# A change to a kernel

A Trainium2 kernel in raw Bass. Each change is traced through the code before it is run; then its result is given, and at the end why.

## The inputs

The reference program's inputs, by name, type and shape:

~~~text
x: float32 [8, 256, 256]
ctx_1024: float32 [8, 256, 256]
mask_SxS_bc0: bool [256, 256]
mask_BxSxS2_if1: int32 [8, 256, 256]
L0_xattn_Wq: float32 [256, 256]
L0_xattn_bq: float32 [256]
L0_xattn_Wk: float32 [256, 256]
L0_xattn_bk: float32 [256]
L0_xattn_Wv: float32 [256, 256]
L0_xattn_bv: float32 [256]
L0_xattn_gamma: float32 [256]
L0_xattn_beta: float32 [256]
L0_ffn_gate_w: float32 [8, 256]
L0_ffn_experts_gate_up: float32 [8, 704, 256]
L0_ffn_experts_down: float32 [8, 256, 352]
L0_ffn_shared_gate_w: float32 [704, 256]
L0_ffn_shared_up_w: float32 [704, 256]
L0_ffn_shared_down_w: float32 [256, 704]
L0_ffn_shared_expert_gate_w: float32 [1, 256]
L1_xattn_Wq: float32 [256, 256]
L1_xattn_Wk: float32 [256, 256]
L1_xattn_Wv: float32 [256, 256]
L1_xattn_hist_W: float32 [256, 512]
L1_xattn_hist_b: float32 [512]
L1_xattn_hist_ln_g: float32 [512]
L1_xattn_hist_ln_b: float32 [512]
L1_xattn_ctx_W1: float32 [512, 128]
L1_xattn_ctx_b1: float32 [128]
L1_xattn_ctx_W2: float32 [128, 1]
L1_xattn_ctx_b2: float32 [1]
L1_xattn_kg_W1: float32 [512, 256]
L1_xattn_kg_b1: float32 [256]
L1_xattn_kg_ln_g: float32 [256]
L1_xattn_kg_ln_b: float32 [256]
L1_xattn_kg_W2: float32 [256, 144]
L1_xattn_kg_b2: float32 [144]
L1_xattn_proj_W: float32 [256, 256]
L1_xattn_proj_b: float32 [256]
L1_ffn_Wg: float32 [256, 8]
L1_ffn_bg: float32 [8]
L1_ffn_W1: float32 [8, 256, 1024]
L1_ffn_b1: float32 [8, 1024]
L1_ffn_W2: float32 [8, 1024, 256]
L1_ffn_b2: float32 [8, 256]
L2_xattn_Wq: float32 [256, 256]
L2_xattn_bq: float32 [256]
L2_xattn_Wk: float32 [256, 256]
L2_xattn_bk: float32 [256]
L2_xattn_Wv: float32 [256, 256]
L2_xattn_bv: float32 [256]
L2_ffn_router_w0: float32 [256, 32]
L2_ffn_wg0: float32 [32, 256, 128]
L2_ffn_wu0: float32 [32, 256, 128]
L2_ffn_wd0: float32 [32, 128, 256]
L2_ffn_router_w1: float32 [256, 32]
L2_ffn_wg1: float32 [32, 256, 128]
L2_ffn_wu1: float32 [32, 256, 128]
L2_ffn_wd1: float32 [32, 128, 256]
L3_xattn_Wq: float32 [256, 256]
L3_xattn_bq: float32 [256]
L3_xattn_Wk: float32 [256, 256]
L3_xattn_bk: float32 [256]
L3_xattn_Wv: float32 [256, 256]
L3_xattn_bv: float32 [256]
L3_xattn_Wo: float32 [256, 256]
L3_xattn_bo: float32 [256]
L3_ffn_w_router: float32 [256, 32]
L3_ffn_w_gate: float32 [32, 256, 256]
L3_ffn_w_up: float32 [32, 256, 256]
L3_ffn_w_down: float32 [32, 256, 256]
~~~

## The kernel

This version passes the check below. Parts that the changes do not touch are left out, as marked.

~~~python
from contextlib import ExitStack
import concourse.bass as bass
from concourse import mybir
F32 = mybir.dt.float32
BF16 = mybir.dt.bfloat16
I32 = mybir.dt.int32
U32 = mybir.dt.uint32
U8 = mybir.dt.uint8
ALU = mybir.AluOpType
ACT = mybir.ActivationFunctionType
X = mybir.AxisListType.X
P = 128
B, SEQ, D = 8, 256, 256
TILES = B * SEQ // P
DC = D // P
QC = SEQ // P
HEADS, HD = 16, 16
GH = 4
# ... lines 19 to 24 left out
class Steps:
    def __init__(self, engine, semaphore):
        self.engine, self.semaphore, self.n = engine, semaphore, 0
    def done(self, instruction):
        instruction.then_inc(self.semaphore, 1)
        self.n = self.n + 1
        self.engine.wait_ge(self.semaphore, self.n)
class Core:
    def __init__(self, nc, whole):
        self.nc, self.whole = nc, whole
    def keep(self, name, shape, dtype=F32):
        return self.whole.enter_context(self.nc.sbuf_tensor(name, shape, dtype))
class Stage:
    def __init__(self, core, name):
        self.core, self.name, self.nc = core, name, core.nc
        self.stack = ExitStack()
# ... lines 41 to 48 left out
    def sb(self, name, shape, dtype=F32):
        return self.stack.enter_context(self.nc.sbuf_tensor(f"{self.name}_{name}", shape, dtype))
    def psum(self, name, shape, dtype=F32):
        return self.stack.enter_context(self.nc.psum_tensor(f"{self.name}_{name}", shape, dtype))
    def sem(self, name):
        self.sems.append(self.nc.alloc_semaphore(f"{self.name}_{name}"))
        return self.sems[-1]
# ... lines 56 to 59 left out
class RowNorm:
# ... lines 61 to 82 left out
    def scales(self, v, g):
# ... lines 84 to 86 left out
        v.scalar_tensor_tensor(self.shift[:, self.tiles(g)], self.mv[:, self.tiles(g), 0], -1.0,
                               self.rstd[:, self.tiles(g)], ALU.mult, ALU.mult).then_inc(self.scaled, 1)
    def row(self, act, t):
        act.wait_ge(self.scaled, t // self.group + 1)
        act.activation(self.xn[:, t, :], self.src[:, t, :], ACT.Identity, bias=self.shift[:, t:t + 1],
                       scale=self.rstd[:, t:t + 1]).then_inc(self.rows_ready, 1)
# ... lines 93 to 113 left out
def first_attention_stage(core, name, x, x_rows, xn, xnT, ctxT, w_dram, gain_bias, router_dram, logits, ident, ones, eps):
    W3 = 3 * DC * D
    GROUPS, GT = B // 2, 4
    with Stage(core, name) as s:
# ... lines 118 to 129 left out
        warm = s.sb("warm", [P, 2])
# ... lines 131 to 153 left out
        def bank_free(engine, norm, k):
            n = [m is norm and l == k for m, l in turns].index(True)
            if n:
                before, l = turns[n - 1]
                engine.wait_ge(before.columns_ready, l + 1)
# ... lines 159 to 267 left out
        def _(act):
# ... lines 269 to 296 left out
            for b in range(B + 2):
                if b < B:
# ... lines 299 to 301 left out
                    for qc in range(QC):
                        last = act.activation(probs[:, qc, :], ps_s[:, qc, :], ACT.Exp,
                                              bias=negmax[:, b % 2, qc:qc + 1], accum_out=total[:, b % 2, qc:qc + 1])
# ... lines 305 to 328 left out
        def _(v):
# ... lines 330 to 334 left out
            def place_value(b):
                v.wait_ge(v_projected, b + 1)
                if b >= 2:
                    v.wait_ge(mixed, b - 1)
                v.tensor_tensor(vv[:, b % 2, :, :], ps_v[:, :, :], bv[:, :].unsqueeze(1).to_broadcast([P, QC, D]),
                                ALU.add).then_inc(v_ready, 1)
# ... lines 341 to 351 left out
            def apply_post(g):
# ... lines 353 to 359 left out
                for t in range(GT * g, GT * (g + 1)):
                    v.scalar_tensor_tensor(x[:, t, :], row[:, t % GT, :], post.rstd[:, t:t + 1], x[:, t, :],
                                           ALU.mult, ALU.add).then_inc(summed, 1)
# ... lines 363 to 403 left out
class FirstRows:
# ... lines 405 to 413 left out
    def wait(self, engine, j):
        u = j % self.ahead
        engine.wait_ge(self.x_in[u], 16 * (self.past[u] + j // self.ahead + 1))
# ... lines 417 to 420 left out
def route_stage(core, name, lg, E, K, NT, tb, ones, xn, xn_dram, first, bias=None, capacity=None, factor=1.0,
                prefetch=None, late=None):
    NK, CH = TILES * K, 4
    with Stage(core, name) as s:
# ... lines 425 to 453 left out
            bias_sb = s.sb("bias", [P, E])
        block = s.block()
        @block.sync
        def _(sp):
            if bias is not None:
                sp.dma_start(bias_sb[:, :], bias.to_broadcast([P, E])).then_inc(bias_loaded, 16)
# ... lines 460 to 477 left out
        def _(act):
# ... lines 479 to 481 left out
            for c in range(NK // CH):
# ... lines 483 to 486 left out
                for n in range(0, CH, K):
                    last = act.activation(digits[:, c % 2, n:n + K, 1, :], tile_hot[:, c % 2, n:n + K, :], ACT.Copy,
                                          scale=float((CH * c + n) // K))
                last.then_inc(chunk_ready, 1)
        @block.tensor
        def _(pe):
            out = ps_tok[:, 0:2 * NT]
            pe.wait_ge(hot_ready, 1)
            flat = hot[:, :, :].rearrange("p t e -> p e t")
            pe.matmul(ps_all, tb.ones16[:, :], flat).then_inc(counted, 1)
            pe.matmul(ps_pos, tb.since[:, :], flat).then_inc(placed, 1)
# ... lines 498 to 505 left out
        def _(v):
# ... lines 507 to 518 left out
            v.tensor_tensor(ex[:, :, :], lg, over_e(top[:, :, 0]), ALU.subtract).then_inc(shifted, 1)
            v.tensor_tensor(ek[:, :, :], top[:, :, 0:K], top[:, :, 0:1].to_broadcast([P, TILES, K]),
                            ALU.subtract).then_inc(shifted, 1)
# ... lines 522 to 592 left out
            v.scalar_tensor_tensor(tb.token_of[:, 0:NT], ps_tok[:, NT:2 * NT], float(P), tokens[:, 0, :],
                                   ALU.mult, ALU.add).then_inc(token_ready, 1)
# ... lines 595 to 602 left out
def norm_route_stage(core, name, x, xn, xnT, router_dram, logits, ident, eps, prefetch):
    GT, PAIRS = 4, TILES // 2
    with Stage(core, name) as s:
        E = router_dram.shape[1] // DC
        router = s.sb("router", [P, DC, E])
        warm = s.sb("warm", [P, 1])
# ... lines 609 to 646 left out
def experts_stage(core, name, NT, rows, chunks, w_dram, tb, xn_dram, y_dram, ident, ones, biased=False, ahead=8,
# ... lines 648 to 652 left out
    with Stage(core, name) as s:
        w = s.sb("w", [P, ahead, W]) if early is None else early.w
        xg, xT = first.xg, s.sb("xT", [P, 2, DC, P])
        warm = s.sb("warm", [P, 1])
# ... lines 657 to 726 left out
        def _(act):
# ... lines 728 to 734 left out
            def nonlinear(j):
# ... lines 736 to 742 left out
                if biased:
                    for c in range(NF):
                        last = act.activation(h[:, p, c, :], ps_g[:, p, c * P:c * P + rows], ACT.Silu,
                                              bias=b1(u, c))
# ... lines 747 to 836 left out
def resident_experts_stage(core, name, NT, E, chunks, weights, slot, tb, first, xn_dram, y_dram, ident, ones,
# ... lines 838 to 843 left out
    with Stage(core, name) as s:
        xg, xT = first.xg, s.sb("xT", [P, 2, DC, P])
        warm = s.sb("warm", [P, 1])
# ... lines 847 to 944 left out
        def _(v):
# ... lines 946 to 956 left out
            def add_late(n):
# ... lines 958 to 962 left out
                v.scalar_tensor_tensor(late.x[:, t, :], late.rows[k][:, t, :], late.coef[:, n:n + 1], late.x[:, t, :],
                                       ALU.mult, ALU.add).then_inc(added, 1)
# ... lines 965 to 982 left out
def combine_norm_stage(core, name, K, tb, y_dram, x, xn, xnT, ident, eps, prefetch):
    GT, DEEP = 4, 8
    with Stage(core, name) as s:
        yg = s.sb("yg", [P, DEEP, K, D])
        warm = s.sb("warm", [P, 1])
# ... lines 988 to 1036 left out
def combine_store_stage(core, name, tb, y_dram, x, xn, out):
    GT = 4
    with Stage(core, name) as s:
# ... lines 1040 to 1050 left out
        def _(v):
            for g in range(TILES // GT):
# ... lines 1053 to 1055 left out
                for t in range(GT * g, GT * (g + 1)):
                    v.wait_ge(y_in[t], 16)
                    v.scalar_tensor_tensor(x[:, t, :], yg[:, t, :], tb.coef[:, t:t + 1], x[:, t, :],
                                           ALU.mult, ALU.add).then_inc(added, 1)
# ... lines 1060 to 1066 left out
def project_norm_stage(core, name, x, mixed, xn, xnT, w_dram, router_dram, logits, ident, eps):
    PAIRS, GT = TILES // 2, 4
    with Stage(core, name) as s:
        w, bias = s.sb("w", [P, DC * D]), s.sb("bias", [P, D])
# ... lines 1071 to 1073 left out
        warm = s.sb("warm", [P, 1])
# ... lines 1075 to 1082 left out
        def _(sp):
            sp.dma_start(bias[:, :], w_dram[0:1, DC * D:].to_broadcast([P, D])).then_inc(bias_loaded, 16)
# ... lines 1085 to 1087 left out
        def _(pool):
            pool.wait_ge(bias_loaded, 16)
            for k in range(PAIRS):
                pool.tensor_tensor(x[:, 2 * k:2 * k + 2, :], x[:, 2 * k:2 * k + 2, :],
                                   bias[:, :].unsqueeze(1).to_broadcast([P, 2, D]), ALU.add).then_inc(biased, 1)
# ... lines 1093 to 1161 left out
PLAIN, MASKED = range(2)
HALF = HEADS // 2
PIECES = 3
PRODUCTS = ((0, 0), (1, 0), (2, 0), (0, 1), (1, 1), (0, 2))
STACK = len(PRODUCTS) * HD
RUNS = tuple((HD * sum(range(n + 1, PIECES + 1)), n) for n in range(PIECES, 0, -1))
SLOTS = 4
LOOPS = 2 * B // SLOTS
VW = LANE
class HeadInputs:
    def __init__(self, s, w_dram, ctxT=None, mask=None, mask_type=I32):
        self.w_dram, self.ctxT, self.mask = w_dram, ctxT, mask
        WB = 3 * DC * D
# ... lines 1175 to 1179 left out
    def load_mask(self, sp, b):
        sp.dma_start(self.mask_in[:, :, :].rearrange("p a n -> p (a n)"), self.mask[b * P:(b + 1) * P, :])\
            .then_inc(self.mask_loaded, 16)
# ... lines 1183 to 1185 left out
    def load_first(self, sp):
# ... lines 1187 to 1192 left out
        if self.mask is not None:
            self.load_mask(sp, 0)
def split_heads_stage(core, name, mode, xnT, inputs, dst, ident, ident16, ones):
    WB = 3 * DC * D
    ROUNDS = 2 * B
    masking = mode == MASKED
    stack_dmas = 2 * len(PRODUCTS)
    with Stage(core, name) as s:
        w, bv, ctx, ctx_loaded = inputs.w, inputs.bv, inputs.ctx, inputs.ctx_loaded
# ... lines 1202 to 1208 stand in the diff
        negmax, max_rest = s.sb("negmax", [P, HALF * QC]), s.sb("max_rest", [P, HALF * QC])
        max_pieces = s.sb("max_pieces", [P, P], BF16)
# ... lines 1211 to 1223 stand in the diff
        pieces_ready, scored, maxed, max_split, max_turned, rows_ready = (
            s.sem(n) for n in ("pieces_ready", "scored", "maxed", "max_split", "max_turned", "rows_ready"))
        stacked, max_placed = ([s.sem(f"{n}{r}") for r in range(SLOTS)] for n in ("stacked", "max_placed"))
        scoredT, exped, mixed, mixedT_ready, turned_back, taken, own = (
            s.sem(n) for n in ("scoredT", "exped", "mixed", "mixedT_ready", "turned_back", "taken", "own"))
        if masking:
            mask_in, mask_loaded = inputs.mask_in, inputs.mask_loaded
            mask_add = s.sb("mask_add", [P, 2, 2, QC * SEQ], BF16)
            masked = s.sb("masked", [P, 2, QC, SEQ])
            mask_ready, maskT_ready = s.sem("mask_ready"), s.sem("maskT_ready")
        block = s.block()
# ... lines 1235 to 1243 stand in the diff
                .then_inc(split_steps, 1)
            engine.wait_ge(split_steps, 3 * u + 2)
            engine.sem_inc(qk_free, 1)
            engine.tensor_copy(flat(got[:, 1, :, :]), flat(rest[:, :, :])).then_inc(split_steps, 1)
            engine.wait_ge(split_steps, 3 * u + 3)
            engine.tensor_tensor(flat(got[:, 2, :, :]), flat(rest[:, :, :]), flat(got[:, 1, :, :]),
                                 ALU.subtract).then_inc(pieces_ready, 1)
        SPLIT_BY_DVE = 2
        def fill_queries(engine, u):
            r = u % SLOTS
            engine.wait_ge(pieces_ready, u + 1)
# ... lines 1255 to 1268 stand in the diff
            def context(b):
# ... lines 1270 to 1283 stand in the diff
                if u + 3 < ROUNDS:
                    fill_queries(sp, u + 3)
                    fill_keys(sp, u + 3)
                if masking and u % 2 == 0 and u // 2 + 2 < B:
                    sp.wait_ge(maskT_ready, u // 2 + 2)
                    inputs.load_mask(sp, u // 2 + 2)
        @block.gpsimd
        def _(pool):
            pool.memset(vv[:, :, :, :, HD + 1:VW], 0.0)
            pool.memset(vv[:, :, :, :, HD:HD + 1], 1.0)
            pool.memset(max_pieces[:, PIECES * HALF * QC:], 0.0).then_inc(constants, 1)
            for u in range(SPLIT_BY_DVE, ROUNDS):
                split(pool, u)
        @block.tensor
        def _(pe):
            pe.wait_ge(w_loaded, 16)
            def project_query_key(u):
                b, p = divmod(u, 2)
                pe.wait_ge(ctx_loaded[b % 2], 16 * (b // 2 + 1))
                if u > 0:
                    pe.wait_ge(qk_taken, u)
                for c in range(DC):
                    pe.matmul(ps_qk[:, 0:SEQ], wq[:, c, p * P:(p + 1) * P], xnT[:, c, b * SEQ:(b + 1) * SEQ],
# ... lines 1307 to 1310 left out
                last.then_inc(projected, 1)
# ... lines 1312 to 1323 left out
            def score(u, h):
                n, r = HALF * u + h, u % SLOTS
                out = ps_m[:, h % 2, :]
                if h == 0:
                    pe.wait_ge(stacked[r], 16 * stack_dmas * (u // SLOTS + 1))
# ... lines 1329 to 1334 left out
            def turn_max(u):
                pe.wait_ge(max_split, u + 1)
                pe.wait_ge(v_placed, min(max(u + 2, 3), ROUNDS))
                pe.transpose(ps_r, max_pieces[:, :], ident16[:, :]).then_inc(max_turned, 1)
            def scoreT(u, h):
                n, r, b = HALF * u + h, u % SLOTS, u // 2
                out = ps_e[:, h % 2, :]
                if h == 0:
                    pe.wait_ge(rows_set, min(u // 2, 1) + 1)
                    pe.wait_ge(max_placed[r], 16 * (u // SLOTS + 1))
                    if masking:
                        pe.wait_ge(maskT_ready, b + 1)
# ... lines 1347 to 1386 left out
            for u in range(ROUNDS):
                if u + 4 < ROUNDS:
                    project_query_key(u + 4)
                for h in range(HALF):
                    scoreT(u, h)
                    if u + 2 < ROUNDS:
# ... lines 1393 to 1395 left out
                    if h == 2 and u + 1 < ROUNDS:
# ... lines 1397 to 1401 left out
                if u + 3 < ROUNDS:
                    project_value(u + 3, u + 2)
            mix(ROUNDS - 1, 1)
            turn_back(ROUNDS - 1)
        @block.scalar
        def _(act):
            act.activation(warm[:, :], ones[:, 0:1], ACT.Exp)
            def constant_rows(r0, r1):
                act.activation(stackK[STACK:STACK + PIECES, r0:r1, :, :].rearrange("a r j n -> a (r j n)"),
                               ones[STACK:STACK + PIECES, 0:1].to_broadcast([PIECES, (r1 - r0) * HALF * SEQ]),
                               ACT.Copy, scale=-1.0 if masking else 1.0).then_inc(rows_set, 1)
# ... lines 1413 to 1418 stand in the diff
                    act.wait_ge(turned_back, u)
                act.copy(mixedT[:, :], ps_o[:, :]).then_inc(mixedT_ready, 1)
            def place_max(u):
                r = u % SLOTS
                act.wait_ge(rows_ready, u + 1)
# ... lines 1424 to 1431 stand in the diff
            for u in range(ROUNDS):
                for h in range(HALF):
                    act.wait_ge(scoredT, HALF * u + h + 1)
# ... lines 1435 to 1440 stand in the diff
                        copy_max(u + 1)
                    if h == 3 and u + 1 < ROUNDS:
                        place_max(u + 1)
            copy_mixed(ROUNDS - 1)
        @block.vector
        def _(v):
# ... lines 1447 to 1461 stand in the diff
                if u == 0:
                    v.wait_ge(constants, 1)
                if u >= SLOTS:
                    v.wait_ge(mixed, 2 * (u - SLOTS) + 2)
                for tc in range(QC):
                    last = v.tensor_tensor(vv[:, r, tc, :, 0:HD],
                                           ps_v[:, tc * P:(tc + 1) * P].rearrange("p (j d) -> p j d", d=HD),
                                           bv[:, p * P:(p + 1) * P].rearrange("p (j d) -> p j d", d=HD), ALU.add)
                last.then_inc(v_placed, 1)
            def make_mask(which, b, ready):
                v.tensor_scalar(mask_add[:, which, b % 2, :], mask_in[:, which, :], 0.0, NEG_BIG,
                                ALU.is_equal, ALU.mult).then_inc(ready, 1)
            def masked_max(u, h):
# ... lines 1475 to 1480 left out
                for qc in range(QC):
                    m = QC * h + qc
                    last = v.tensor_tensor_reduce(out=masked[:, h % 2, qc, :],
                                                  in0=ps_m[:, h % 2, qc * SEQ:(qc + 1) * SEQ],
                                                  in1=mask_add[:, 0, b % 2, qc * SEQ:(qc + 1) * SEQ], scale=1.0,
# ... lines 1486 to 1488 left out
            def row_max(u, h):
                if masking:
                    return masked_max(u, h)
                v.wait_ge(scored, HALF * u + h + 1)
                v.tensor_reduce(negmax[:, QC * h:QC * (h + 1)],
                                ps_m[:, h % 2, :].rearrange("p (k n) -> p k n", k=QC), X,
                                ALU.max, negate=True).then_inc(maxed, 1)
            def split_max(u):
# ... lines 1497 to 1500 left out
                steps.done(v.tensor_tensor(max_rest[:, :], negmax[:, :], max_piece[0], ALU.subtract))
                steps.done(v.tensor_copy(max_piece[1], max_rest[:, :]))
                v.tensor_tensor(max_piece[2], max_rest[:, :], max_piece[1], ALU.subtract).then_inc(max_split, 1)
            def finish(u):
                b, p = divmod(u, 2)
                v.wait_ge(turned_back, u + 1)
                for n in range(2):
                    out = ps_b[:, n * SEQ:(n + 1) * SEQ].rearrange("p (q j d) -> p q j d", q=QC, j=GH)
                    last = v.reciprocal(inv[:, :, n * GH:(n + 1) * GH], out[:, :, :, HD])
                steps.done(last)
                for n in range(2):
                    out = ps_b[:, n * SEQ:(n + 1) * SEQ].rearrange("p (q j d) -> p q j d", q=QC, j=GH)
                    last = v.tensor_tensor(mixed_sb[:, :, n * GH:(n + 1) * GH, :], out[:, :, :, 0:HD],
                                           inv[:, :, n * GH:(n + 1) * GH].unsqueeze(3).to_broadcast([P, QC, GH, HD]),
                                           ALU.mult)
# ... lines 1516 to 1518 left out
                got = mixed_sb[:, :, :, :].rearrange("p q j d -> p q (j d)")
                if masking:
                    v.tensor_tensor(to, to, got, ALU.add)
                else:
                    v.tensor_copy(to, got)
            if masking:
# ... lines 1525 to 1551 stand in the diff
                    if masking and h == 2 and u % 2 == 0 and u // 2 + 1 < B:
                        make_mask(1, u // 2 + 1, maskT_ready)
                    if masking and h == 2 and u % 2 == 1 and (u + 3) // 2 < B:
                        v.wait_ge(mask_loaded, 16 * ((u + 3) // 2 + 1))
                        make_mask(0, (u + 3) // 2, mask_ready)
                    if h == 5 and u > 0:
                        finish(u - 1)
            finish(ROUNDS - 1)
def conv_heads_stage(core, name, xnT, inputs, dst, ident, ident16, ones, kernels):
    WB = 3 * DC * D
    ALL = SLOTS * HALF
    stack_dmas = 2 * len(PRODUCTS)
    def at(i, r):
        return i + r // SLOTS, r % SLOTS
    with Stage(core, name) as s:
        w, w_loaded, ctx, ctx_loaded = inputs.w, inputs.w_loaded, inputs.ctx, inputs.ctx_loaded
# ... lines 1568 to 1574 stand in the diff
        shifts, band = s.sb("shifts", [P, TAPS, P + 2]), s.sb("band", [P, 2, TAPS, P + 2])
        taps = s.sb("taps", [P, 2, HALF, TAPS * TAPS])
        sT = s.sb("sT", [P, 2, QC, SEQ + 2])
        mixes = s.sb("mixes", [P, 2, QC, SEQ])
        probs, probsT = s.sb("probs", [P, 2, QC, SEQ]), s.sb("probsT", [P, HALF, QC * SEQ])
# ... lines 1580 to 1582 left out
        mixed_sb = s.sb("mixed_sb", [P, QC, HALF, HD])
        warm = s.sb("warm", [P, 1])
        ps_s, ps_c, ps_t = (s.psum(n, [P, 2, 512]) for n in ("ps_s", "ps_c", "ps_t"))
        ps_p, ps_o = s.psum("ps_p", [P, 512]), s.psum("ps_o", [P, 512])
        sp_passed, split_steps = s.sem("sp_passed"), s.sem("split_steps")
        projected, v_projected, qk_taken, v_placed, pieces_ready = (
            s.sem(n) for n in ("projected", "v_projected", "qk_taken", "v_placed", "pieces_ready"))
# ... lines 1590 to 1595 left out
        stacked = [s.sem(f"stacked{r}") for r in range(SLOTS)]
        block = s.block()
        def heads(i, r, lags):
            for h in range(HALF):
                for lag, step in lags:
                    H = HALF * r + h - lag
                    if not (isinstance(i, int) and ALL * i + H < 0):
                        step(i + H // ALL, H % ALL)
                yield h
        @block.sync
        def _(sp):
            for b in range(2):
# ... lines 1608 to 1614 stand in the diff
                if not (isinstance(i, int) and u < SLOTS):
# ... lines 1616 to 1623 stand in the diff
                passed()
                sp.dma_start(ctx[:, (r // 2 + 1) % 2, :, :], xnT[:, :, dyn(b, SEQ)])\
                    .then_inc(ctx_loaded[(r // 2 + 1) % 2], 16)
            def sequence(i, r, more):
                stack(i, r)
# ... lines 1629 to 1636 stand in the diff
                sequence(i, 2, True)
            sequence(LOOPS - 1, 0, True)
            sequence(LOOPS - 1, 2, False)
        @block.tensor
        def _(pe):
# ... lines 1642 to 1644 left out
            def project_query_key(i, r):
# ... lines 1646 to 1648 left out
                if not (isinstance(i, int) and u < 5):
                    pe.wait_ge(taken, u - 4)
                for n, weights in enumerate((wq, wk)):
# ... lines 1652 to 1654 left out
                last.then_inc(projected, 1)
            def project_value(i, r):
                b, p = 2 * i + r // 2, r % 2
                pe.wait_ge(ctx_loaded[(r // 2) % 2], 16 * (i + 1))
                pe.wait_ge(qk_taken, SLOTS * i + r + 1)
# ... lines 1660 to 1665 left out
            def score(i, H):
                r, h, n = H // HALF, H % HALF, ALL * i + H
                if h == 0:
                    pe.wait_ge(stacked[r], 16 * stack_dmas * (i + 1))
# ... lines 1670 to 1750 left out
        def _(act):
# ... lines 1752 to 1754 left out
            def place_values(i, r):
# ... lines 1756 to 1759 left out
                act.copy(vv[:, r, :, :, 0:HD], ps_p[:, 0:QC * P].rearrange("p (t j d) -> p t j d", t=QC, d=HD))\
                    .then_inc(v_placed, 1)
            def exponential(i, H):
# ... lines 1763 to 1765 left out
                for qc in range(QC):
                    last = act.activation(probs[:, h % 2, qc, :], mixes[:, h % 2, qc, :], ACT.Exp,
                                          bias=least[:, h % 2, qc:qc + 1], scale=-1.0)
# ... lines 1769 to 1774 left out
            def copy_mixed(i, r):
                u = SLOTS * i + r
                act.wait_ge(mixed, 2 * u + 4)
                if not (isinstance(i, int) and u == 0):
                    act.wait_ge(turned_back, u)
                act.copy(mixedT[:, :], ps_o[:, :]).then_inc(mixedT_ready, 1)
            def loop(i, projections):
                for r in range(SLOTS):
                    for h in heads(i, r, ((0, exponential), (1, copy_turned))):
                        if h == 2 and not (isinstance(i, int) and SLOTS * i + r == 0):
# ... lines 1785 to 1792 stand in the diff
            loop(LOOPS - 1, 1)
            copy_turned(LOOPS - 1, ALL - 1)
            copy_mixed(LOOPS - 1, SLOTS - 1)
        @block.gpsimd
        def _(pool):
            pool.memset(vv[:, :, :, :, HD + 1:VW], 0.0)
            pool.memset(vv[:, :, :, :, HD:HD + 1], 1.0)
# ... lines 1800 to 1807 left out
            with pool.Fori(0, LOOPS) as i:
                for r in range(SLOTS):
# ... lines 1810 to 1815 left out
                    for h in range(HALF):
                        pool.wait_ge(convolved, HALF * u + h + 1)
                        pool.sem_inc(band_free, 1)
                        for dq in range(TAPS):
                            last = pool.tensor_scalar(band[:, h % 2, dq, :], shifts[:, 0, :],
                                                      taps[:, r % 2, h, dq * TAPS:dq * TAPS + 1], None, ALU.mult)
                        last.then_inc(band_begun, 1)
        @block.vector
        def _(v):
# ... lines 1825 to 1827 left out
            v.tensor_scalar(keepT[:, :, :].rearrange("p k n -> p (k n)"), mask_in[:, 1, :], -1.0, 1.0,
                            ALU.mult, ALU.add).then_inc(own, 1)
            v.tensor_scalar(mask_add[:, :, :].rearrange("p k n -> p (k n)"), mask_in[:, 0, :], -NEG_BIG, None, ALU.mult)\
# ... lines 1831 to 1835 left out
            def split(i, r, part):
                u, p = SLOTS * i + r, r % 2
                flat = lambda t: t.rearrange("p a n -> p (a n)")
                if part == 0:
                    v.wait_ge(projected, u + 1)
                    v.tensor_scalar(qk[:, 0, :], ps_p[:, 0:SEQ], w[:, WB + p:WB + p + 1], -HD ** -0.5,
                                    ALU.add, ALU.mult)
                    v.tensor_scalar(qk[:, 1, :], ps_p[:, SEQ:], w[:, WB + DC + p:WB + DC + p + 1], None,
# ... lines 1844 to 1862 stand in the diff
                v.wait_ge(scored, n + 1)
                v.wait_ge(convolved, n + 1)
                v.tensor_tensor(sT[:, h % 2, :, 1:SEQ + 1], ps_s[:, h % 2, :].rearrange("p (k n) -> p k n", k=QC),
                                keepT[:, :, :], ALU.mult).then_inc(masked, 1)
                if h == 7 and not (isinstance(i, int) and n < HALF):
                    finish(i + (H // HALF - 1) // SLOTS, (H // HALF - 1) % SLOTS)
            def widen_band(i, H):
                r, h, n = H // HALF, H % HALF, ALL * i + H
                v.wait_ge(band_begun, n + 1)
                for d in range(1, TAPS):
                    for dq in range(TAPS):
                        out, tap = band[:, h % 2, dq, :], dq * TAPS + d
                        last = v.scalar_tensor_tensor(out, shifts[:, d, :], taps[:, r % 2, h, tap:tap + 1], out,
                                                      ALU.mult, ALU.add)
# ... lines 1877 to 1879 left out
            def row_max(i, H):
                h, n = H % HALF, ALL * i + H
                v.wait_ge(convolved, n + 3)
                v.wait_ge(exped, n + 1)
                v.sem_inc(rows_passed, 1)
                for qc in range(QC):
                    last = v.tensor_tensor_reduce(out=mixes[:, h % 2, qc, :], in0=ps_c[:, h % 2, qc * SEQ:(qc + 1) * SEQ],
                                                  in1=mask_add[:, qc, :], scale=1.0, scalar=-NEG_BIG,
                                                  op0=ALU.add, op1=ALU.min, accum_out=least[:, h % 2, qc:qc + 1])
                last.then_inc(maxed, 1)
# ... lines 1890 to 1922 left out
def shared_kernels_stage(core, name, xnT, gate_logit, w_dram, x, ctxT, a, ident, ones, eps, tb, kernels):
# ... lines 1924 to 1927 left out
    CC = C // P
# ... lines 1929 to 1933 left out
    with Stage(core, name) as s:
# ... lines 1935 to 2124 left out
        def _(act):
# ... lines 2126 to 2138 left out
            def first_layer(k):
# ... lines 2140 to 2142 left out
                act.activation(a1[:, k % 2, :], ps_c[:, 0:2 * P], ACT.Gelu, bias=b1).then_inc(a1_ready, 1)
            def tail(slot):
# ... lines 2145 to 2147 left out
                elif slot == S_KG:
                    act.wait_ge(relay, KG_VAR)
                    act.activation(k_work[:, 0:1], k_mv[:, 1:2], ACT.Sqrt, bias=eps[0:B, :]).then_inc(relay, 1)
# ... lines 2151 to 2156 left out
            for slot in range(SLOT_N):
# ... lines 2158 to 2161 left out
                if slot == B:
                    act.wait_ge(aggregated, 1)
                    act.activation(std[:, :], mv[:, :, 1], ACT.Sqrt, bias=eps).then_inc(std_ready, 1)
# ... lines 2165 to 2170 left out
        def _(v):
# ... lines 2172 to 2196 left out
            def normalise(k):
                for t in (2 * k, 2 * k + 1):
                    if t >= 4:
                        v.wait_ge(gelued, t - 3)
                    v.scalar_tensor_tensor(row[:, t % 4, :], z[:, t, :], mv[:, t, 0:1], gb[:, 0, :],
                                           ALU.subtract, ALU.mult).then_inc(centred, 1)
                for t in (2 * k, 2 * k + 1):
                    v.wait_ge(centred, t + 1)
                    v.scalar_tensor_tensor(row[:, t % 4, :], row[:, t % 4, :], rstd[:, t:t + 1], gb[:, 1, :],
                                           ALU.mult, ALU.add).then_inc(normed, 1)
# ... lines 2207 to 2216 left out
            def tail(slot):
                if slot == S_COLUMNS - 1:
# ... lines 2219 to 2225 left out
                    v.tensor_tensor(pool_w[:, :, :], pool_w[:, :, :],
                                    pool_n[:, 2, :].unsqueeze(2).to_broadcast([1, B, SEQ]), ALU.mult).then_inc(relay, 1)
# ... lines 2228 to 2237 left out
                elif slot == S_TURN:
                    v.wait_ge(relay, POOLED_TURNED)
                    got = ps_a[:, 1, :].rearrange("p (c g l) -> p c g l", c=CC, g=GH)
# ... lines 2241 to 2256 left out
                elif slot == S_TAPS:
# ... lines 2258 to 2265 left out
                    v.tensor_tensor(taps[:, :, :], taps[:, :, :], over_taps(2), ALU.mult).then_inc(relay, 1)
# ... lines 2267 to 2301 left out
def build(nc, ins, outs, stages=99):
    i = ins
    with ExitStack() as whole:
# ... lines 2305 to 2353 left out
        with Stage(core, "layer1") as layer1:
# ... lines 2355 to 2357 left out
            inputs = HeadInputs(layer1, i["heads1"], mask=i["mask1"], mask_type=U8)
# ... lines 2359 to 2363 left out
        with Stage(core, "rows1") as rows:
            first = FirstRows(rows, ahead=4)
            route_stage(core, "route1", logits[:, :, 0:8], 8, 1, NT, tb, ones, xn, xn_dram, first,
                        bias=i["router_bias1"])
            experts_stage(core, "experts1", NT, P, [P] * 8, i["experts1"], tb, xn_dram, y_dram, ident, ones,
                          biased=True, ahead=4, first=first)
        with Stage(core, "layer2") as layer2:
            inputs = HeadInputs(layer2, i["heads2"], i["ctxT"], i["mask2"])
# ... lines 2372 to 2390 left out
        with Stage(core, "layer3") as layer3:
            inputs = HeadInputs(layer3, i["heads3"], i["ctxT"])
# ... lines 2393 to 2424 left out
        E, _, F = gate.shape
# ... lines 2426 to 2433 left out
    I = g("L0_ffn_experts_down").shape[2]
# ... lines 2435 to 2487 left out
~~~

## The check

Each version is built for the chip and then run in the instruction-level simulator with its race detector on. The run must end, and the outputs must be finite and agree with the reference within bounds. A version can fail by a data race, a semaphore race, a deadlock, NaN or inf, wrong values, a read of memory that it has not written, or a refusal by the build. The simulator fills memory that was never written with NaN and refuses most reads of bytes that still belong to an earlier tile. The race detector takes semaphore waits and drains, with what follows from them, as order. Queue order serves between TensorE's matmuls and transposes, except in the row-tile case below; on another engine it does not order a compute instruction's write after an earlier compute instruction's read, whatever the distance. It also counts as data races, when nothing orders them, two engines on one PSUM bank and 32-partition quadrant, reads included; two matmuls from different row tiles of one tiling mode into one bank and quadrant; and two Pool instructions in which different Q7 cores both read or both write the same 16 partitions, the cores being counted from each operand's start partition. A wait on an engine's compute instruction covers its earlier compute instructions. Most reads of SBUF or PSUM bytes last written under another tensor's name are refused, padding included.

## Change 1, to the kernel above

~~~diff
--- before.py
+++ after.py
@@ -1202,7 +1202,7 @@
         w_loaded, bv_loaded = inputs.w_loaded, inputs.bv_loaded
         wq, wk, wv = (w[:, n * DC * D:(n + 1) * DC * D].rearrange("p (c n) -> p c n", c=DC) for n in range(3))
         qk, rest = s.sb("qk", [P, 2, SEQ]), s.sb("rest", [P, 2, SEQ])
-        pieces = s.sb("pieces", [P, 2, PIECES, 2, SEQ], BF16)
+        pieces = s.sb("pieces", [P, SLOTS, PIECES, 2, SEQ], BF16)
         stackQ, stackK = (s.sb(n, [P, SLOTS, HALF, SEQ], BF16) for n in ("stackQ", "stackK"))
         vv = s.sb("v", [P, SLOTS, QC, HALF, VW])
         probsT = s.sb("probsT", [P, HALF, QC * SEQ])
@@ -1211,13 +1211,14 @@
         max_rows = s.sb("max_rows", [PIECES * HALF * QC, P], BF16)
         mixedT = s.sb("mixedT", [P, QC * SEQ])
         inv, mixed_sb = s.sb("inv", [P, QC, HALF]), s.sb("mixed_sb", [P, QC, HALF, HD])
-        warm = s.sb("warm", [P, 1])
+        warm, scaled_bias = s.sb("warm", [P, 1]), s.sb("scaled_bias", [P, DC])
         max_piece = [max_pieces[:, n * HALF * QC:(n + 1) * HALF * QC] for n in range(PIECES)]
         ps_m, ps_e = s.psum("ps_m", [P, 2, 512]), s.psum("ps_e", [P, 2, 512])
         ps_qk, ps_o, ps_b = (s.psum(n, [P, 512]) for n in ("ps_qk", "ps_o", "ps_b"))
         ps_vr = s.psum("ps_vr", [P, 512])
         ps_v, ps_r = ps_vr[:, 0:QC * P], ps_vr[:, QC * P:QC * P + P // 2].bitcast(BF16)
-        split_steps, qk_free, rows_set = (s.sem(n) for n in ("split_steps", "qk_free", "rows_set"))
+        split_steps, qk_free, rows_set, bias_scaled = (
+            s.sem(n) for n in ("split_steps", "qk_free", "rows_set", "bias_scaled"))
         constants = s.sem("constants")
         projected, v_projected, qk_taken, v_placed = (s.sem(n) for n in
                                                       ("projected", "v_projected", "qk_taken", "v_placed"))
@@ -1235,9 +1236,9 @@
         flat = lambda t: t.rearrange("p a n -> p (a n)")
         def split(engine, u):
             engine.wait_ge(qk_taken, u + 1)
-            if u > 1:
-                engine.wait_ge(stacked[(u - 2) % SLOTS], 16 * stack_dmas * ((u - 2) // SLOTS + 1))
-            got = pieces[:, u % 2]
+            if u >= SLOTS:
+                engine.wait_ge(stacked[u % SLOTS], 16 * stack_dmas * (u // SLOTS))
+            got = pieces[:, u % SLOTS]
             engine.tensor_copy(flat(got[:, 0, :, :]), flat(qk[:, :, :])).then_inc(split_steps, 1)
             engine.wait_ge(split_steps, 3 * u + 1)
             engine.tensor_tensor(flat(rest[:, :, :]), flat(qk[:, :, :]), flat(got[:, 0, :, :]), ALU.subtract)\
@@ -1255,14 +1256,14 @@
             if u >= SLOTS:
                 engine.wait_ge(scoredT, HALF * (u - SLOTS + 1))
             for n, (a, _) in enumerate(PRODUCTS):
-                engine.dma_start(stackQ[n * HD:(n + 1) * HD, r, :, :], pieces[:, u % 2, a, 0, :]).then_inc(stacked[r], 16)
+                engine.dma_start(stackQ[n * HD:(n + 1) * HD, r, :, :], pieces[:, r, a, 0, :]).then_inc(stacked[r], 16)
         def fill_keys(engine, u):
             r = u % SLOTS
             engine.wait_ge(pieces_ready, u + 1)
             if u >= SLOTS:
                 engine.wait_ge(scoredT, HALF * (u - SLOTS + 1))
             for n, (_, a) in enumerate(PRODUCTS):
-                engine.dma_start(stackK[n * HD:(n + 1) * HD, r, :, :], pieces[:, u % 2, a, 1, :]).then_inc(stacked[r], 16)
+                engine.dma_start(stackK[n * HD:(n + 1) * HD, r, :, :], pieces[:, r, a, 1, :]).then_inc(stacked[r], 16)
         BY_BOTH = 2
         @block.sync
         def _(sp):
@@ -1270,14 +1271,14 @@
                 sp.wait_ge(v_projected, 2 * (b - 2) + 2)
                 inputs.load_context(sp, b)
             for u in range(3):
-                if u == 2:
-                    context(2)
                 fill_queries(sp, u)
                 if u >= BY_BOTH:
                     fill_keys(sp, u)
-            if masking:
-                sp.wait_ge(maskT_ready, 1)
-                inputs.load_mask(sp, 1)
+                if u == 0:
+                    context(2)
+                if u == 1 and masking:
+                    sp.wait_ge(maskT_ready, 1)
+                    inputs.load_mask(sp, 1)
             for u in range(ROUNDS):
                 if u % 2 and (u + 5) // 2 < B:
                     context((u + 5) // 2)
@@ -1413,6 +1414,17 @@
             def copy_max(u):
                 act.wait_ge(max_turned, u + 1)
                 act.copy(max_rows[:, :], ps_r[0:PIECES * HALF * QC, :]).then_inc(rows_ready, 1)
+            def take_query_key(u):
+                p = u % 2
+                act.wait_ge(projected, u + 1)
+                if u == 0:
+                    act.wait_ge(bias_scaled, 1)
+                else:
+                    act.wait_ge(qk_free, u)
+                act.activation(qk[:, 0, :], ps_qk[:, 0:SEQ], ACT.Identity, bias=scaled_bias[:, p:p + 1],
+                               scale=HD ** -0.5)
+                act.activation(qk[:, 1, :], ps_qk[:, SEQ:], ACT.Identity, bias=w[:, WB + DC + p:WB + DC + p + 1])\
+                    .then_inc(qk_taken, 1)
             def copy_mixed(u):
                 act.wait_ge(mixed, 2 * u + 2)
                 if u > 0:
@@ -1424,8 +1436,12 @@
                 act.dma_start(stackQ[STACK:STACK + PIECES, r, :, :].rearrange("a j (q n) -> a (j q) n", q=QC),
                               max_rows[:, :]).then_inc(max_placed[r], 16)
             constant_rows(0, SLOTS // 2)
-            for u in range(BY_BOTH):
-                fill_keys(act, u)
+            take_query_key(0)
+            take_query_key(1)
+            fill_keys(act, 0)
+            take_query_key(2)
+            fill_keys(act, 1)
+            take_query_key(3)
             constant_rows(SLOTS // 2, SLOTS)
             copy_max(0)
             place_max(0)
@@ -1435,6 +1451,8 @@
                     if u > 0:
                         act.wait_ge(mixed, 2 * (u - 1) + h // GH + 1)
                     act.activation(probsT[:, h, :], ps_e[:, h % 2, :], ACT.Exp).then_inc(exped, 1)
+                    if h == 0 and u + 4 < ROUNDS:
+                        take_query_key(u + 4)
                     if h == 1 and u > 0:
                         copy_mixed(u - 1)
                     if h == 2 and u + 1 < ROUNDS:
@@ -1447,15 +1465,7 @@
             steps = Steps(v, own)
             v.wait_ge(w_loaded, 16)
             v.wait_ge(bv_loaded, 16)
-            def take_query_key(u):
-                p = u % 2
-                v.wait_ge(projected, u + 1)
-                if u > 0:
-                    v.wait_ge(qk_free, u)
-                v.tensor_scalar(qk[:, 0, :], ps_qk[:, 0:SEQ], w[:, WB + p:WB + p + 1], HD ** -0.5,
-                                ALU.add, ALU.mult)
-                v.tensor_scalar(qk[:, 1, :], ps_qk[:, SEQ:], w[:, WB + DC + p:WB + DC + p + 1], None,
-                                ALU.add).then_inc(qk_taken, 1)
+            v.tensor_scalar(scaled_bias[:, :], w[:, WB:WB + DC], HD ** -0.5, None, ALU.mult).then_inc(bias_scaled, 1)
             def place_value(u):
                 r, p = u % SLOTS, u % 2
                 v.wait_ge(v_projected, u + 1)
@@ -1525,27 +1535,23 @@
                 v.wait_ge(mask_loaded, 16)
                 make_mask(0, 0, mask_ready)
                 make_mask(1, 0, maskT_ready)
-            for u in range(4):
-                take_query_key(u)
-                if u < SPLIT_BY_DVE:
-                    split(v, u)
-                if u > 0:
-                    place_value(u - 1)
+            for u in range(SPLIT_BY_DVE):
+                split(v, u)
+            for u in range(3):
+                place_value(u)
             for h in range(HALF):
                 row_max(0, h)
             split_max(0)
+            for h in range(HALF):
+                row_max(1, h)
             if masking:
                 v.wait_ge(mask_loaded, 32)
                 make_mask(0, 1, mask_ready)
-            for h in range(HALF):
-                row_max(1, h)
             for u in range(ROUNDS):
                 if 0 < u and u + 2 < ROUNDS:
                     place_value(u + 2)
                 if u + 1 < ROUNDS:
                     split_max(u + 1)
-                if u + 4 < ROUNDS:
-                    take_query_key(u + 4)
                 for h in range(HALF):
                     if u + 2 < ROUNDS:
                         row_max(u + 2, h)
@@ -1568,7 +1574,7 @@
         mask_in, masks_loaded = inputs.mask_in, inputs.mask_loaded
         wq, wk, wv = (w[:, n * DC * D:(n + 1) * DC * D].rearrange("p (c n) -> p c n", c=DC) for n in range(3))
         qk, rest = s.sb("qk", [P, 2, SEQ]), s.sb("rest", [P, 2, SEQ])
-        pieces = s.sb("pieces", [P, PIECES, 2, SEQ], BF16)
+        pieces = s.sb("pieces", [P, SLOTS, PIECES, 2, SEQ], BF16)
         stackQ, stackK = (s.sb(n, [STACK, SLOTS, HALF, SEQ], BF16) for n in ("stackQ", "stackK"))
         vv = s.sb("v", [P, SLOTS, QC, HALF, VW])
         keepT, mask_add = s.sb("keepT", [P, QC, SEQ]), s.sb("mask_add", [P, QC, SEQ])
@@ -1608,7 +1614,7 @@
                 sp.dma_start(ctx[:, b, :, :], xnT[:, :, b * SEQ:(b + 1) * SEQ]).then_inc(ctx_loaded[b], 16)
             def passed():
                 sp.sem_inc(sp_passed, 1)
-            def stack(i, r):
+            def stack(i, r, keys=True):
                 u = SLOTS * i + r
                 sp.wait_ge(pieces_ready, u + 1)
                 passed()
@@ -1616,8 +1622,10 @@
                     sp.wait_ge(scored, HALF * (u - SLOTS + 1))
                     passed()
                 for n, (a, b) in enumerate(PRODUCTS):
-                    sp.dma_start(stackQ[n * HD:(n + 1) * HD, r, :, :], pieces[:, a, 0, :]).then_inc(stacked[r], 16)
-                    sp.dma_start(stackK[n * HD:(n + 1) * HD, r, :, :], pieces[:, b, 1, :]).then_inc(stacked[r], 16)
+                    sp.dma_start(stackQ[n * HD:(n + 1) * HD, r, :, :], pieces[:, r, a, 0, :]).then_inc(stacked[r], 16)
+                    if keys:
+                        sp.dma_start(stackK[n * HD:(n + 1) * HD, r, :, :], pieces[:, r, b, 1, :])\
+                            .then_inc(stacked[r], 16)
             def context(i, r):
                 b = 2 * i + r // 2 + 1
                 sp.wait_ge(v_projected, 2 * (b - 1))
@@ -1629,8 +1637,8 @@
                 if more:
                     context(i, r)
                 stack(i, r + 1)
-            stack(0, 0)
-            stack(0, 1)
+            stack(0, 0, keys=False)
+            stack(0, 1, keys=False)
             sequence(0, 2, True)
             with sp.Fori(1, LOOPS - 1) as i:
                 sequence(i, 0, True)
@@ -1785,8 +1793,14 @@
                             copy_mixed(*at(i, r - 1))
                         if h == 3 and r < projections:
                             place_values(*at(i, r + 3))
+            def fill_keys(r):
+                act.wait_ge(pieces_ready, r + 1)
+                for n, (_, a) in enumerate(PRODUCTS):
+                    act.dma_start(stackK[n * HD:(n + 1) * HD, r, :, :], pieces[:, r, a, 1, :]).then_inc(stacked[r], 16)
             for r in range(3):
                 place_values(0, r)
+                if r < 2:
+                    fill_keys(r)
             loop(0, SLOTS)
             with act.Fori(1, LOOPS - 1) as i:
                 loop(i, SLOTS)
@@ -1844,19 +1858,19 @@
                                     ALU.add).then_inc(qk_taken, 1)
                 elif part == 1:
                     v.wait_ge(qk_taken, u + 1)
-                    if not (isinstance(i, int) and u == 0):
-                        v.wait_ge(stacked[(r - 1) % SLOTS], 16 * stack_dmas * (i + (r - 1) // SLOTS + 1))
-                    v.tensor_copy(flat(pieces[:, 0, :, :]), flat(qk[:, :, :])).then_inc(split_steps, 1)
+                    if not (isinstance(i, int) and u < SLOTS):
+                        v.wait_ge(stacked[r], 16 * stack_dmas * i)
+                    v.tensor_copy(flat(pieces[:, r, 0, :, :]), flat(qk[:, :, :])).then_inc(split_steps, 1)
                 elif part == 2:
                     v.wait_ge(split_steps, 3 * u + 1)
-                    v.tensor_tensor(flat(rest[:, :, :]), flat(qk[:, :, :]), flat(pieces[:, 0, :, :]), ALU.subtract)\
+                    v.tensor_tensor(flat(rest[:, :, :]), flat(qk[:, :, :]), flat(pieces[:, r, 0, :, :]), ALU.subtract)\
                         .then_inc(split_steps, 1)
                 elif part == 3:
                     v.wait_ge(split_steps, 3 * u + 2)
-                    v.tensor_copy(flat(pieces[:, 1, :, :]), flat(rest[:, :, :])).then_inc(split_steps, 1)
+                    v.tensor_copy(flat(pieces[:, r, 1, :, :]), flat(rest[:, :, :])).then_inc(split_steps, 1)
                 elif part == 4:
                     v.wait_ge(split_steps, 3 * u + 3)
-                    v.tensor_tensor(flat(pieces[:, 2, :, :]), flat(rest[:, :, :]), flat(pieces[:, 1, :, :]),
+                    v.tensor_tensor(flat(pieces[:, r, 2, :, :]), flat(rest[:, :, :]), flat(pieces[:, r, 1, :, :]),
                                     ALU.subtract).then_inc(pieces_ready, 1)
             def drop_masked(i, H):
                 h, n = H % HALF, ALL * i + H
~~~

### Trace

1. Hunks in order.
- Split stage: `pieces` goes from 2 slots to `SLOTS` = 4, which is 3072 B × 4 = 12288 B per partition, up 6144 B.
- New `scaled_bias` [P, 2] fp32 and new semaphore `bias_scaled`.
- `split`: the `stacked` wait moves from u-2 to u-4, and the slot becomes u % 4.
- `fill_queries` and `fill_keys` read `pieces[:, r, ...]`.
- SP prologue: `context(2)` now follows `fill_queries(0)`, and the mask load follows `fill_queries(1)`.
- `take_query_key` moves from VectorE to ScalarE. It reads `ps_qk`, writes `qk`, waits on `qk_free` and increments `qk_taken`.
- ACT prologue: take 0, take 1, fill_keys 0, take 2, fill_keys 1, take 3. The main loop takes u+4 after h == 0.
- VectorE: computes `scaled_bias`; the prologue is split 0, split 1, place 0..2, maxima; `make_mask(0, 1)` comes after `row_max(1, h)`.
- Conv stage: `pieces` gets 4 slots (up 9216 B), and the first two key fills go to ScalarE.
- Conv `split`: waits on `stacked[r]` at `16 * stack_dmas * i`.

2. Arithmetic of the moved take. The old form was (ps + b)·s. The new form is ps·s + (b·s), with `scaled_bias` = b·HD^-0.5, so the value is the same up to rounding. Key half: scale defaults to 1, bias is the `w` column. The operands are a PSUM input, an SBUF fp32 output and [P,1] pointers, which ScalarE may use. `scaled_bias` is written once by VectorE after `w_loaded`. ScalarE waits `bias_scaled` ≥ 1 at u == 0, which also covers the later uses.

3. Bank `ps_qk`. PE waits `qk_taken` ≥ u before `project_query_key(u)`, and ACT waits `projected` ≥ u+1. The increment sits on the second activation, so it covers the first. The bank alternates between PE and ACT cleanly.

4. Buffer `qk`. Take(u) waits `qk_free` ≥ u. The split engine issues `engine.sem_inc(qk_free, 1)` after `wait_ge(split_steps, 3 * u + 2)`, when the copy and the subtraction have read `qk`. ACT's overwrite is therefore ordered after both reads, given that the step counts mean what they say.

5. Do the step counts still mean what they say at the handover between engines? Splits 0 and 1 run on VectorE, and splits from `SPLIT_BY_DVE` = 2 onwards run on Pool, all sharing `split_steps`, `rest` and `pieces_ready`. By hand for split(1) on VectorE:
- copy: step 4. Wait 4. Subtraction into `rest`: step 5. Wait `3*1+2` = 5.
- `sem_inc(qk_free, 1)` makes it 2.
- copy `got[1]` from `rest`: step 6. Wait `3*1+3` = 6.
- last subtraction reads `rest` and increments `pieces_ready` to 2.

6. What Pool needs for split(2): `engine.wait_ge(qk_taken, 3)`. The `u >= SLOTS` wait does not apply, since 2 < 4. `qk_taken` = 3 comes from ACT's `take_query_key(2)`, which waits `projected` ≥ 3 and `qk_free` ≥ 2. Before it ACT ran `fill_keys(act, 0)`, which waits only `pieces_ready` ≥ 1. `fill_keys(act, 1)`, which would wait `pieces_ready` ≥ 2, comes after take(2). So this chain leaves VectorE at `qk_free` = 2, which precedes step 6 and the last subtraction.

7. Before the change, take(2) ran on VectorE after the whole of `split(v, 1)`, so a wait on `qk_taken` ≥ 3 covered VectorE's earlier instructions. That cover went with the removed block. Could `projected` ≥ 3 bring it back? `project_query_key(2)` waits `qk_taken` ≥ 2, which is take(1), needing only `qk_free` ≥ 1. The PE prologue is in lines left out. A value projection placed ahead of it might wait on `v_placed`, but the printed lines show nothing of the kind, and `v_placed` 1 would be needed only by a second value projection.

8. Consequence for the semaphore. Pool's first `tensor_copy` of split(2) increments `split_steps`, and nothing orders it after VectorE's copy of step 6 or after VectorE's `wait_ge(split_steps, 6)`. Starting at 5, either increment can bring the value to 6. VectorE's wait can then be met by Pool's copy while `got[:, 1]` is still being written. That is one wait that different increments can meet.

9. The same gap on memory: Pool writes `rest` after waiting `split_steps` ≥ 7. Seven increments require all six of VectorE's plus Pool's copy, so steps 1 to 6 are complete. VectorE's last subtraction of split(1) reads `rest`, however, and increments only `pieces_ready`. Pool's write of `rest` is unordered with that read, which is a data race as well. Likewise Pool's `pieces_ready` increment for split(2) is unordered with VectorE's for split(1), so SP's `pieces_ready` ≥ 2 has two possible sources. The step-8 fault lies one Pool instruction before the write of `rest`.

10. Later splits. Pool split(4) waits `stacked[0]` ≥ 192, from 12 DMAs of 16. Split(15) waits `stacked[3]` ≥ 192·3. These full totals cover the previous reads of that slot. Between two Pool splits, the wait for the new first copy covers the last subtraction before it.

11. Deadlock? ACT take(1) needs split(0) to reach step 2, which needs take(0) and `bias_scaled`; VectorE issues that first. In the loop PE projects u+4 before `scoreT(u, 0)`, ACT takes it after exponential h == 0, and Pool's split(u+3) needs only slot u-1, stacked long before. No circle appears in the printed lines.

12. Mask order: `make_mask(0, 1)` waits `mask_loaded` 32. SP issues the load after `maskT_ready` 1, which comes before the splits on VectorE. `row_max(1)` uses batch 0, so moving the mask later is harmless.

13. Conv stage. All splits are on VectorE. Part 2 of u+1 writes `rest` after waiting for its own copy, which covers part 4 of u. For i = 0, `stacked[r]` gets 6 queries from SP and 6 keys from ACT, 192 in all, matching PE's `16 * stack_dmas * (i + 1)`. Round i ≥ 1 waits 192·i on the same slot, and new increments need `pieces_ready` of that round. This part is consistent. The space total cannot be formed.

14. Weighing. The printed lines leave VectorE's tail of split(1) and Pool's head of split(2) unordered. The analysis does not depend on simulated timing, since a detector goes by waits. The shared counter `split_steps` is hit by Pool's first copy, before Pool's write of `rest`. A semaphore race is the forecast, with a data race on `rest` as the runner-up; only an unseen PE wait could close both.

Verdict before the run: it fails with a semaphore race (chance of passing: 6 in 100).

### Result

The version failed with a semaphore race.

~~~text
SemaphoreRace: Pool (I-15971) increments semaphore 105:heads2_split_steps from 6 to 7 and is not ordered after DVE (I-18344)'s wait for it >= 6, which can be met by DVE (I-18342) (incremented it to 6) and also by this update: on hardware the wait may pass after either.
~~~

## Trying a fix

Step 8 found it: Pool's copy of split(2), I-15971, takes heads2_split_steps from 6 to 7, unordered after VectorE's wait I-18344 for 6, met by I-18342. A wait for `pieces_ready` 2 before Pool's first split supplies the order and also covers the read of `rest` in step 9.

~~~diff
--- before.py
+++ after.py
@@ -1237,4 +1237,6 @@
         def split(engine, u):
             engine.wait_ge(qk_taken, u + 1)
+            if u == SPLIT_BY_DVE:
+                engine.wait_ge(pieces_ready, u)
             if u >= SLOTS:
                 engine.wait_ge(stacked[u % SLOTS], 16 * stack_dmas * (u // SLOTS))
~~~

`pieces_ready` 2 is VectorE's last subtraction of split(1), issued after its wait for 6, so Pool's increments of `split_steps` and `pieces_ready` and its write of `rest` all follow. No cycle arises: VectorE needs only take(1) for that split. No space is added. The risk left is another order that VectorE's removed takes gave to later instructions; the printed waits on `scored` and `mixed` appear to cover those. Chance of passing: 85 in 100.

The patched version passed the check.

The run confirms that Pool's split(2), held until `pieces_ready` 2, passes the check; it was not run on a chip. The patch cures the fault and gives up only the overlap of that split with VectorE's tail of split(1). ScalarE's takes stay. The conv stage needs no such wait, as all its splits are on VectorE. The forecast's cover by `scored` is partly a guess with masking, since the head of `masked_max` is left out.

## Why change 1 failed

The rule is the race detector's, for a wait for at least a count: an increment that the wait did not count but that can also meet it must come after that wait, or after the increments that it counted. In the earlier kernel VectorE ran take(2) after all of split(1), so Pool's `qk_taken` wait covered split(1).

A chip is exposed. If the wait passes early, the subtraction may read `got[:, 1]` before the copy lands, and the Trainium skill's VectorE page says the DRAIN does not make a same-engine read-after-write safe. How often timing would allow this is not run.

The trace in hindsight. The forecast was right. Step 6 decided it, by following `qk_free` = 2 through ScalarE's take(2) to Pool, and step 8 gives the very wait and increment of the message. Step 13 is too wide: only slots 0 and 1 get their first keys from ScalarE, while SP stacks those of slots 2 and 3; its total of 192 stands.

Step 7 rested partly on the left-out PE prologue. The result settles that nothing there orders the pair. Step 9 named a second fault, the write of `rest` against VectorE's last subtraction, and the unordered `pieces_ready` increments. No message shows either, but the patched version closes both with the wait for `pieces_ready` at the head of Pool's split(2).

To carry over. When a producer step moves to another engine, check whether its queue position ordered two engines that share a counting semaphore and a scratch buffer. Trace whether the second engine's first increment still comes after the first engine's last wait, or after the increments that this wait counts, and its first write after the last read.
